# A change to a kernel

A Trainium2 kernel in raw Bass. Each change is traced through the code before it is run; then its result is given, and at the end why.

## The inputs

From the reference program:

~~~python
kernel_name = 'mk_adj_resnorm_d2_adj_r2_05a495'
~~~

The reference program's inputs, by name, type and shape:

~~~text
x: float32 [64, 128, 128]
adj: float32 [128, 128]
L0_gnn_Wg0: float32 [128, 128]
L0_gnn_bg0: float32 [128]
L0_gnn_Wg1: float32 [128, 128]
L0_gnn_bg1: float32 [128]
L0_gnn_Wih: float32 [4, 512, 128]
L0_gnn_Whh: float32 [4, 512, 128]
L0_gnn_bih: float32 [4, 512]
L0_gnn_bhh: float32 [4, 512]
L1_gnn_W1: float32 [256, 128]
L1_gnn_b1: float32 [256]
L1_gnn_g1: float32 [256]
L1_gnn_be1: float32 [256]
L1_gnn_W2: float32 [128, 256]
L1_gnn_b2: float32 [128]
L1_gnn_g2: float32 [128]
L1_gnn_be2: float32 [128]
~~~

## The kernel

This version passes the check below. Parts that the changes do not touch are left out, as marked.

~~~python
import concourse.bass as bass
from concourse import mybir
from concourse.alu_op_type import AluOpType as ALU
from contextlib import ExitStack
F32 = mybir.dt.float32
F32R = mybir.dt.float32r
ACT = mybir.ActivationFunctionType
AX = mybir.AxisListType
B, T, D = 64, 128, 128
HID = 256
HALVES = HID // D
GATES = 4
I, F, G, O = range(GATES)
SKIPS = 4
NB = 4
COLS = NB * T
SLOTS = 2
CHUNKS = B // NB
EPS = 1e-5
FUNCS = {I: ACT.Sigmoid, F: ACT.Sigmoid, G: ACT.Tanh, O: ACT.Sigmoid}
ROW_BIH, ROW_BHH = 0, SKIPS * GATES
ROW_BG0 = 2 * SKIPS * GATES
# ... lines 23 to 28 left out
NROWS = ROW_BE2 + 1
def lstm_plan(p):
    windows = T // p
    per_chunk = 8 if windows % 16 == 0 else 7
    return per_chunk, windows // (per_chunk * SLOTS)
def gates_of(step):
    return [I, G, O] if step == 0 else [I, G, F, O]
def need(engine, counter, value):
    if not (isinstance(value, int) and value <= 0):
        engine.wait_ge(counter, value)
def at_chunk(j, stage):
    c = j - stage
    return None if isinstance(c, int) and not 0 <= c < CHUNKS else c
def pipelined(engine, lag, unroll, iteration):
    first = -(-(lag + SLOTS) // unroll) * unroll
    for j in range(first):
        iteration(j, j % unroll)
    with engine.Fori(first, CHUNKS - unroll + 1, unroll) as j:
        for n in range(unroll):
            iteration(j + n, n)
    for j in range(CHUNKS, CHUNKS + lag):
        iteration(j, j % unroll)
def build(nc, x, adj, Wg0, bg0, Wg1, bg1, Wih, Whh, bih, bhh, W1, b1, g1, be1, W2, b2, g2, be2, out):
# ... lines 52 to 54 left out
    with kept:
        def sb(name, shape, dt=F32, where=kept):
            return where.enter_context(nc.sbuf_tensor(name, shape, dt))
        def sem(name):
            return kept.enter_context(nc.semaphore(name))
        H_hi = sb("H_hi", [128, T, B], F32R)
        H_lo = sb("H_lo", [128, T, B], F32R)
        ident = sb("ident", [128, 128])
# ... lines 63 to 67 left out
        bank = [kept.enter_context(nc.psum_tensor(f"bank{n}", [128, COLS], F32)) for n in range(8)]
# ... lines 69 to 78 left out
def first_gnn(nc, sb, sem, mem, bank, x_v, adj, Wg0, bg0, Wg1, bg1, Wih, Whh, bih, bhh, W1, b1, g1, be1,
# ... lines 80 to 82 left out
    NG = len(P1_GATES)
    def tile(name, shape, dt=F32):
        return sb(name, shape, dt, mem)
# ... lines 86 to 96 left out
    ones = tile("ones", [128, 128])
    agg_bias = tile("agg_bias", [128, 1, T])
    rows = tile("rows", [NROWS, D])
    w1_nat = tile("w1_nat", [128, HALVES, D])
    w2_nat = tile("w2_nat", [128, HALVES, D])
    GROUPS = [(0, 0)] + [(p, k) for p in range(1, SKIPS) for k in range(2)]
# ... lines 103 to 119 left out
    ones_made = sem("ones_made")
# ... lines 121 to 128 left out
    agg_made, agg_out = sem("agg_made"), sem("agg_out")
# ... lines 130 to 136 left out
    P_ADJ, P_ROWS, P_W, P_HAT, P_LSTM = 1, 2, 3, 4, 5
    LATE = {CHUNKS + k: (1 + 2 * k, 2 + 2 * k) for k in range(len(GROUPS) // 2)}
    def group_bank(n):
        return agg_bank if n and n % 2 == 0 else spare
    def by_gate(ap):
        return ap.rearrange("p (g d) -> p g d", g=GATES)
    with nc.Block() as block:
        @block.sync
        def _(sp):
            sp.dma_start(adj_sb[:, :], adj).then_inc(adj_in, 16)
            for k in range(SLOTS):
                sp.dma_start(xs[k][:, :, :], x_v[:, k * NB:(k + 1) * NB, :]).then_inc(x_in[k], 16)
            sp.dma_start(wg0[:, :], Wg0).then_inc(wg_in, 16)
            sp.dma_start(wg1[:, :], Wg1).then_inc(wg_in, 16)
            sp.dma_start(bg1_row[:, :], bg1.rearrange("(o d) -> o d", o=1)).then_inc(wg_in, 16)
            sp.dma_start(w1_nat[:, :, :], W1.rearrange("(n h) d -> h n d", n=HALVES)).then_inc(small_in, 16)
            sp.dma_start(w2_nat[:, :, :], W2.rearrange("o (n h) -> o n h", n=HALVES)).then_inc(small_in, 16)
            with sp.Fori(SLOTS, CHUNKS - SLOTS + 1, SLOTS) as c:
                for k in range(SLOTS):
                    sp.wait_ge(agg_made, c + (k - SLOTS + 1))
                    sp.dma_start(xs[k][:, :, :], x_v[:, bass.ds((c + k) * NB, NB), :]).then_inc(x_in[k], 16)
        @block.gpsimd
        def _(pool):
            nc.gpsimd.memset(ident[:, :], 0.0).then_inc(ident_zero, 1)
            nc.gpsimd.memset(ones[:, :], 1.0).then_inc(ones_made, 1)
            pool.wait_ge(ident_zero, 1)
            nc.gpsimd.affine_select(out=ident[:, :], in_=ident[:, :], compare_op=ALU.not_equal, fill=1.0, base=0,
                                    pattern=[[-1, 128]], channel_multiplier=1).then_inc(ident_made, 1)
        @block.tensor
        def _(pe):
            def weight_group(n):
                pe.wait_ge(w_in[n], 16)
                need(pe, prep_lo, n - 1)
                for g in range(GATES):
                    last = nc.tensor.transpose(group_bank(n)[:, g * D:(g + 1) * D], w_nat[n][:, g, :], ident[:, :])
                last.then_inc(prep_made, 1)
# ... lines 173 to 238 left out
        def _(act):
            for n, (p, k) in enumerate(GROUPS):
                if n == 1:
                    act.dma_start(rows[ROW_BIH:ROW_BHH, :], bih.rearrange("p (g h) -> (p g) h", g=GATES)).then_inc(rows_in, 16)
                    act.dma_start(rows[ROW_BHH:ROW_BG0, :], bhh.rearrange("p (g h) -> (p g) h", g=GATES)).then_inc(rows_in, 16)
                    for row, v, size in ((ROW_BG0, bg0, 1), (ROW_B1, b1, HALVES), (ROW_G1, g1, HALVES), (ROW_BE1, be1, HALVES),
                                         (ROW_B2, b2, 1), (ROW_G2, g2, 1), (ROW_BE2, be2, 1)):
                        act.dma_start(rows[row:row + size, :], v.rearrange("(n h) -> n h", n=size)).then_inc(rows_in, 16)
                act.dma_start(w_nat[n][:, :, :], (Wih, Whh)[k][p].rearrange("(g h) d -> h g d", g=GATES)).then_inc(w_in[n], 16)
            def weight_group(n):
                p, k = GROUPS[n]
                act.wait_ge(prep_made, P_LSTM + n)
                nc.scalar.copy(w_hi[p][k][:, :, :], by_gate(group_bank(n)[:, :])).then_inc(prep_hi, 1)
            def early(j):
                if j == 0:
                    act.wait_ge(dve_prep, 5)
                    nc.scalar.activation(degs[:, 6:7], degs[:, 4:5], ACT.Sqrt).then_inc(root_out, 1)
                if j == 1:
                    act.wait_ge(prep_made, P_W)
                    nc.scalar.copy(w1T[:, :, :], bank[2][:, 0:2 * D].rearrange("p (n d) -> p n d", n=HALVES))
                    nc.scalar.copy(w2T[:, :, :], bank[2][:, 2 * D:4 * D].rearrange("p (n d) -> p n d", n=HALVES)).then_inc(act_prep, 1)
                if j == 2:
                    weight_group(0)
            act.wait_ge(prep_made, P_ADJ)
            nc.scalar.copy(adjT[:, :], bank[0][:, 0:T]).then_inc(act_prep, 1)
            nc.scalar.copy(bg1_all[:, 0, :], bank[0][:, 128:256])
            nc.scalar.copy(a_normT[:, :], bank[0][:, 256:384]).then_inc(act_prep, 1)
            def iteration(j, n):
                lstm = at_chunk(j, CELL)
                if lstm is not None:
                    need(act, state_made, lstm)
                    for k, g in enumerate(P1_GATES):
                        act.wait_ge(gates_made, lstm * NG + (k + 1))
                        nc.scalar.activation(gate[g][:, :], gate_bank[g][:, :], FUNCS[g],
                                             bias=gate_bias[:, g:g + 1]).then_inc(gates_out, 1)
                c, k = at_chunk(j, H2), (n - H2) % SLOTS
                if c is not None:
                    act.wait_ge(h2_made, c + 1)
                    nc.scalar.activation(h2_hi[k][:, :], h2_bank[:, :], ACT.Relu).then_inc(h2_hi_out, 1)
                if lstm is not None:
                    act.wait_ge(cell_made, lstm + 1)
                    nc.scalar.activation(cell_tanh[:, :], cell[:, :], ACT.Tanh).then_inc(tanh_out, 1)
                c = at_chunk(j, H1)
                if c is not None:
                    act.wait_ge(pre1_out, c + 1)
                    nc.scalar.activation(h1[:, :, :], pre1[:, :, :], ACT.Relu).then_inc(h1_out, 1)
                c = at_chunk(j, AGG)
                if c is not None:
                    act.wait_ge(agg_made, c + 1)
                    nc.scalar.copy(agg[:, :], agg_bank[:, :]).then_inc(agg_out, 1)
                if isinstance(j, int):
                    early(j)
                    for n in LATE.get(j, ()):
                        weight_group(n)
            pipelined(act, CELL, SLOTS, iteration)
# ... lines 294 to 296 left out
            def step(ins):
                done[0] += 1
                ins.then_inc(dve_prep, 1)
                dve.wait_ge(dve_prep, done[0])
            def weight_group(n):
                p, k = GROUPS[n]
                dve.wait_ge(prep_hi, n + 1)
                nc.vector.tensor_tensor(w_lo[p][k][:, :, :], by_gate(group_bank(n)[:, :]), w_hi[p][k][:, :, :].bitcast(F32),
                                        ALU.subtract).then_inc(prep_lo, 1)
# ... lines 306 to 368 left out
def lstms(nc, sb, sem, mem, bank, H_hi, H_lo, gate_bias, w_hi, w_lo):
# ... lines 370 to 384 left out
    START = 2
# ... lines 386 to 392 left out
    def positions(buf, i, p, per_chunk, x, step):
        first = i * (SLOTS * per_chunk) + x * per_chunk
        grouped = buf[:, 0:T // p * p, :].rearrange("d (w s) b -> d w s b", s=p)
        return grouped[:, bass.ds(first, per_chunk), step, :]
    def earlier(i, p):
        covered, read = (SLOTS * lstm_plan(q)[0] * q for q in (p - 1, p))
        return i * (read // covered) + -(-read // covered)
    with nc.Block() as block:
        @block.gpsimd
        def _(pool):
            for counters in (gates_made, gates_out, cell_made, tanh_out, state_out, forgot, split):
                for x in range(SLOTS):
                    pool.sem_inc(counters[x], START)
        @block.tensor
        def _(pe):
            for p, per_chunk, iters, at, per in plan:
                n = per_chunk * B
                with pe.Fori(0, iters) as i:
                    if p > 2:
                        _, _, _, at0, per0 = plan[p - 3]
                        for y in range(SLOTS):
                            pe.wait_ge(state_out[y], earlier(i, p) * per0["steps"] + at0["steps"])
                    gate_no = 0
                    for step in range(p):
                        gates = gates_of(step)
                        for x in range(SLOTS):
                            pe.wait_ge(gates_out[x], i * per["gates"] + (at["gates"] + gate_no))
                            in_hi = positions(H_hi, i, p, per_chunk, x, step)
                            in_lo = positions(H_lo, i, p, per_chunk, x, step)
                            for g in gates:
                                ps = bank[x * GATES + g][:, 0:n]
                                nc.tensor.matmul(ps, w_hi[p - 1][0][:, g, :], in_hi, start=True, stop=False)
                                nc.tensor.matmul(ps, w_hi[p - 1][0][:, g, :], in_lo, start=False, stop=False)
                                last = nc.tensor.matmul(ps, w_lo[p - 1][0][:, g, :], in_hi, start=False, stop=step == 0)
                                if step == 0:
                                    last.then_inc(gates_made[x], 1)
                        if step > 0:
                            for x in range(SLOTS):
                                pe.wait_ge(state_out[x], i * per["steps"] + (at["steps"] + step))
                                for g in gates:
                                    ps = bank[x * GATES + g][:, 0:n]
                                    nc.tensor.matmul(ps, w_hi[p - 1][1][:, g, :], state_hi[x][:, 0:n], start=False, stop=False)
                                    nc.tensor.matmul(ps, w_hi[p - 1][1][:, g, :], state_lo[x][:, 0:n], start=False, stop=False)
                                    nc.tensor.matmul(ps, w_lo[p - 1][1][:, g, :], state_hi[x][:, 0:n],
                                                     start=False, stop=True).then_inc(gates_made[x], 1)
                        gate_no += len(gates)
        @block.scalar
        def _(act):
            for p, per_chunk, iters, at, per in plan:
                n = per_chunk * B
                def gate_functions(i, x, step, gate_no, which):
                    for k in which:
                        g, j = gates_of(step)[k], (p - 1) * GATES + gates_of(step)[k]
                        act.wait_ge(gates_made[x], i * per["gates"] + (at["gates"] + gate_no + k + 1))
                        nc.scalar.activation(act_sb[x][g][:, 0:n], bank[x * GATES + g][:, 0:n], FUNCS[g],
                                             bias=gate_bias[:, j:j + 1]).then_inc(gates_out[x], 1)
                def tanh_of_cell(i, x, step):
                    act.wait_ge(cell_made[x], i * per["steps"] + (at["steps"] + step + 1))
                    nc.scalar.activation(cell_tanh[x][:, 0:n], cell[x][:, 0:n], ACT.Tanh).then_inc(tanh_out[x], 1)
                with act.Fori(0, iters) as i:
                    gate_no = 0
                    for step in range(p):
                        count = len(gates_of(step))
                        for x in range(SLOTS):
                            if step == 0:
                                act.wait_ge(split[x], i * (2 * per["steps"]) + (2 * (at["steps"] - START) + START - 1))
                            gate_functions(i, x, step, gate_no, range(2))
                            if x > 0:
                                tanh_of_cell(i, x - 1, step)
                            gate_functions(i, x, step, gate_no, range(2, count))
                        tanh_of_cell(i, SLOTS - 1, step)
                        gate_no += count
        @block.vector
        def _(dve):
            base_forgot = START
            for p, per_chunk, iters, at, per in plan:
                n = per_chunk * B
                per_forgot = 2 * (p - 1)
                def cell_input(i, x, step, gate_no):
                    gate = act_sb[x]
                    dve.wait_ge(gates_out[x], i * per["gates"] + (at["gates"] + gate_no + 2))
                    target, counter = (cell[x], cell_made[x]) if step == 0 else (cell_in[x], forgot[x])
                    nc.vector.tensor_tensor(target[:, 0:n], gate[I][:, 0:n], gate[G][:, 0:n], ALU.mult).then_inc(counter, 1)
                def cell_update(i, x, step, gate_no):
                    gate = act_sb[x]
                    dve.wait_ge(gates_out[x], i * per["gates"] + (at["gates"] + gate_no + 3))
                    nc.vector.tensor_tensor(cell[x][:, 0:n], gate[F][:, 0:n], cell[x][:, 0:n], ALU.mult).then_inc(forgot[x], 1)
                    dve.wait_ge(forgot[x], i * per_forgot + (base_forgot + 2 * step))
                    nc.vector.tensor_tensor(cell[x][:, 0:n], cell[x][:, 0:n], cell_in[x][:, 0:n], ALU.add).then_inc(cell_made[x], 1)
                def new_state(i, x, step, gate_no):
                    dve.wait_ge(gates_out[x], i * per["gates"] + (at["gates"] + gate_no + len(gates_of(step))))
                    dve.wait_ge(tanh_out[x], i * per["steps"] + (at["steps"] + step + 1))
                    nc.vector.tensor_tensor(state[x][:, 0:n], act_sb[x][O][:, 0:n], cell_tanh[x][:, 0:n],
                                            ALU.mult).then_inc(split[x], 1)
                def split_state(i, x, step):
                    if step == p - 1:
                        to_hi = positions(H_hi, i, p, per_chunk, x, step)
                        to_lo = positions(H_lo, i, p, per_chunk, x, step)
                        st = state[x][:, 0:n].rearrange("p (w b) -> p w b", b=B)
                    else:
                        to_hi, to_lo, st = state_hi[x][:, 0:n], state_lo[x][:, 0:n], state[x][:, 0:n]
                    done = i * (2 * per["steps"]) + 2 * (at["steps"] - START + step) + START
                    dve.wait_ge(split[x], done + 1)
                    nc.vector.tensor_copy(to_hi, st).then_inc(split[x], 1)
                    dve.wait_ge(split[x], done + 2)
                    nc.vector.tensor_tensor(to_lo, st, to_hi.bitcast(F32), ALU.subtract).then_inc(state_out[x], 1)
                with dve.Fori(0, iters) as i:
                    gate_no = 0
                    for step in range(p):
                        for x in range(SLOTS):
                            cell_input(i, x, step, gate_no)
                            if x > 0:
                                new_state(i, x - 1, step, gate_no)
                            if step > 0:
                                cell_update(i, x, step, gate_no)
                            if x > 0:
                                split_state(i, x - 1, step)
                        new_state(i, SLOTS - 1, step, gate_no)
                        split_state(i, SLOTS - 1, step)
                        gate_no += len(gates_of(step))
                base_forgot += iters * per_forgot
def second_gnn(nc, sb, sem, mem, bank, x_v, out_v, H_hi, H_lo, ident, a_hatT, w1T, w2T, cols):
    x1 = sb("x1", [128, B, D])
    hid = [sb(f"hid{n}", [128, B * T]) for n in range(HALVES)]
    o_all = hid[0]
    RING = 4
    xr = [sb(f"xr{k}", [128, NB, D]) for k in range(SLOTS)]
    h_sum = [sb(f"h_sum{k}", [128, NB, T]) for k in range(SLOTS)]
    res = [sb(f"res{k}", [128, NB, D]) for k in range(SLOTS)]
    normed = [sb(f"normed{k}", [128, NB, D]) for k in range(RING)]
    hh = [sb(f"hh{k}", [128, HALVES, COLS]) for k in range(SLOTS)]
    agg = [hh[k][:, 0, :] for k in range(SLOTS)]
    y = h_sum
    st = [sb(f"st{k}", [128, NB, 6]) for k in range(SLOTS)]
    sums = [sb(f"sums{k}", [128, NB, 2]) for k in range(SLOTS)]
    diff, sqdiff, mean, var_sum, root, rstd, shift_row = (
        [sb(f"{n}{k}", [128, NB, 1]) for k in range(SLOTS)]
        for n in ("diff", "sqdiff", "mean", "var_sum", "root", "rstd", "shift_row"))
    eps = sb("eps", [128, 1])
    warm = sb("warm", [128, 1])
    bst = [sb(f"bst{n}", [128, CHUNKS, 6]) for n in range(3)]
    bmv = sb("bmv", [128, 3, 2])
    broot, brs, scale, mshift, shift = (sb(n, [128, 3, 1]) for n in ("broot", "brs", "scale", "mshift", "shift"))
    xr_in = [sem(f"xr_in{k}") for k in range(SLOTS)]
    stored = [sem(f"stored{k}") for k in range(RING)]
    eps_made, bn_root, bn_step, bn1_done, bn2_done = (sem(n) for n in ("eps_made", "bn_root", "bn_step", "bn1_done", "bn2_done"))
    hsum_out, hT_made, res_out = (sem(n) for n in ("hsum_out", "hT_made", "res_out"))
    x1_kept = [sem(f"x1_kept{k}") for k in range(SLOTS)]
    st_out, sums_out, sqdiff_out, var_out, root_out, rstd_out, shift_out, part_a, part_b = (
        sem(n) for n in ("st_out", "sums_out", "sqdiff_out", "var_out", "ln_root_out", "rstd_out", "shift_out", "part_a", "part_b"))
    agg_made, agg_out, hid_made, hid_out, bst_out = (sem(n) for n in ("agg2_made", "agg2_out", "hid_made", "hid_out", "bst_out"))
    hh_out, o_made, o_out, ost_out = (sem(n) for n in ("hh_out", "o_made", "o_out", "ost_out"))
    y_out, yT_made, res2_out = (sem(n) for n in ("y_out", "yT_made", "res2_out"))
    TURN, LN, LN_END, AGG, HIDDEN, STATS = range(6)
    def ln_start(dve, c, past, k):
        for b in range(NB):
            last = nc.vector.bn_stats(st[k][:, b, :], res[k][:, b, :])
        last.then_inc(st_out, 1)
        dve.wait_ge(st_out, c + (past + 1))
        nc.vector.tensor_tensor(sums[k][:, :, :], st[k][:, :, 1:3], st[k][:, :, 4:6], ALU.add)
        nc.vector.tensor_tensor(diff[k][:, :, 0], st[k][:, :, 1], st[k][:, :, 4], ALU.subtract).then_inc(sums_out, 1)
        dve.wait_ge(sums_out, c + (past + 1))
        nc.vector.tensor_scalar(mean[k][:, :, 0], sums[k][:, :, 0], 0.5, None, ALU.mult)
        nc.vector.scalar_tensor_tensor(out=sqdiff[k][:, :, 0], in0=diff[k][:, :, 0], scalar=D / 4, in1=diff[k][:, :, 0],
                                       op0=ALU.mult, op1=ALU.mult).then_inc(sqdiff_out, 1)
        dve.wait_ge(sqdiff_out, c + (past + 1))
        nc.vector.tensor_tensor(var_sum[k][:, :, 0], sqdiff[k][:, :, 0], sums[k][:, :, 1], ALU.add).then_inc(var_out, 1)
    def ln_root(act, c, past, k):
        act.wait_ge(var_out, c + (past + 1))
        nc.scalar.activation(root[k][:, :, 0], var_sum[k][:, :, 0], ACT.Sqrt, bias=eps[:, 0:1], scale=1.0 / D).then_inc(root_out, 1)
    def ln_scale(dve, c, past, k):
        dve.wait_ge(root_out, c + (past + 1))
        nc.vector.reciprocal(rstd[k][:, :, 0], root[k][:, :, 0]).then_inc(rstd_out, 1)
        dve.wait_ge(rstd_out, c + (past + 1))
        nc.vector.scalar_tensor_tensor(out=shift_row[k][:, :, 0], in0=mean[k][:, :, 0], scalar=-1.0, in1=rstd[k][:, :, 0],
                                       op0=ALU.mult, op1=ALU.mult).then_inc(shift_out, 1)
    def ln_by_act(act, c, past, k, target, batches):
        act.wait_ge(shift_out, c + (past + 1))
        for b in batches:
            last = nc.scalar.activation(target[:, b, :], res[k][:, b, :], ACT.Identity, bias=shift_row[k][:, b, :],
                                        scale=rstd[k][:, b, :])
        last.then_inc(part_a, 1)
    def ln_by_dve(k, target, batches):
        for b in batches:
            last = nc.vector.tensor_scalar(target[:, b, :], res[k][:, b, :], mean[k][:, b, 0:1], rstd[k][:, b, 0:1],
                                           ALU.subtract, ALU.mult)
        last.then_inc(part_b, 1)
    ACT1, DVE1 = range(0, 3), range(3, NB)
    ACT3, DVE3 = range(0, 3), range(3, NB)
    def batch_norm(dve, count, which, gain, bias, done):
        lo, hi = which[0], which[-1] + 1
        for n in which:
            last = nc.vector.bn_aggr(bmv[:, n, :], bst[n][:, :, :].rearrange("p c s -> p (c s)"))
        last.then_inc(bn_step, 1)
        dve.wait_ge(bn_root, count // 4 + 1)
        nc.vector.reciprocal(brs[:, lo:hi, 0], broot[:, lo:hi, 0]).then_inc(bn_step, 1)
        dve.wait_ge(bn_step, count + 2)
        nc.vector.tensor_tensor(scale[:, lo:hi, 0], brs[:, lo:hi, 0], gain, ALU.mult).then_inc(bn_step, 1)
        dve.wait_ge(bn_step, count + 3)
        nc.vector.tensor_tensor(mshift[:, lo:hi, 0], bmv[:, lo:hi, 0], scale[:, lo:hi, 0], ALU.mult).then_inc(bn_step, 1)
        dve.wait_ge(bn_step, count + 4)
        nc.vector.tensor_tensor(shift[:, lo:hi, 0], bias, mshift[:, lo:hi, 0], ALU.subtract).then_inc(done, 1)
    def columns(c):
        return bass.ds(c * COLS, COLS)
    def batches_of(c):
        return bass.ds(c * NB, NB)
    with nc.Block() as block:
        @block.sync
        def _(sp):
            def keep(c, k):
                sp.wait_ge(part_a, c + 1)
                sp.wait_ge(part_b, c + 1)
                sp.dma_start(x1[:, batches_of(c), :], normed[k][:, :, :]).then_inc(x1_kept[k], 16)
            for k in range(SLOTS):
                sp.dma_start(xr[k][:, :, :], x_v[:, k * NB:(k + 1) * NB, :]).then_inc(xr_in[k], 16)
            with sp.Fori(SLOTS, CHUNKS - SLOTS + 1, SLOTS) as c:
                for k in range(SLOTS):
                    sp.wait_ge(res_out, c + (k - SLOTS + 1))
                    sp.dma_start(xr[k][:, :, :], x_v[:, batches_of(c + k), :]).then_inc(xr_in[k], 16)
                    keep(c + (k - SLOTS), k)
            for c in range(CHUNKS - SLOTS, CHUNKS):
                keep(c, c % SLOTS)
            with sp.Fori(0, CHUNKS - RING + 1, RING) as c:
                for k in range(RING):
                    sp.wait_ge(part_a, c + (CHUNKS + k + 1))
                    sp.wait_ge(part_b, c + (CHUNKS + k + 1))
                    sp.dma_start(out_v[:, batches_of(c + k), :], normed[k][:, :, :]).then_inc(stored[k], 16)
            for k in range(RING):
                sp.wait_ge(stored[k], 16 * (CHUNKS // RING) + 16)
        @block.gpsimd
        def _(pool):
            for k in range(RING):
                pool.sem_inc(stored[k], 16)
            nc.gpsimd.memset(eps[:, :], EPS).then_inc(eps_made, 1)
            def sum_parts(c, n):
                k = n % SLOTS
                need(pool, hT_made, c + (1 - SLOTS))
                nc.gpsimd.tensor_tensor(h_sum[k][:, :, :].rearrange("p b t -> p t b"), H_hi[:, :, batches_of(c)].bitcast(F32),
                                        H_lo[:, :, batches_of(c)].bitcast(F32), ALU.add).then_inc(hsum_out, 1)
            pipelined(pool, 0, SLOTS, sum_parts)
        @block.tensor
        def _(pe):
            def first_pass(j, n):
                c, k = at_chunk(j, AGG), (n - AGG) % SLOTS
                if c is not None:
                    pe.wait_ge(part_a, c + 1)
                    pe.wait_ge(part_b, c + 1)
                    need(pe, agg_out, c + (1 - SLOTS))
                    for b in range(NB):
                        last = nc.tensor.matmul(bank[2 + k][:, b * T:(b + 1) * T], normed[k][:, b, :], a_hatT[:, :], start=True, stop=True)
                    last.then_inc(agg_made, 1)
                c, k = at_chunk(j, HIDDEN), (n - HIDDEN) % SLOTS
                if c is not None:
                    pe.wait_ge(agg_out, c + 1)
                    need(pe, hid_out, c + (1 - SLOTS))
                    for h in range(HALVES):
                        last = nc.tensor.matmul(bank[4 + 2 * k + h][:, :], w1T[:, h, :], agg[k], start=True, stop=True)
                    last.then_inc(hid_made, 1)
                c, k = at_chunk(j, TURN), (n - TURN) % SLOTS
                if c is not None:
                    pe.wait_ge(hsum_out, c + 1)
                    need(pe, res_out, c + (1 - SLOTS))
                    for b in range(NB):
                        last = nc.tensor.transpose(bank[k][:, b * D:(b + 1) * D], h_sum[k][:, b, :], ident[:, :])
                    last.then_inc(hT_made, 1)
            def second_pass(c, n):
                k = n % SLOTS
                pe.wait_ge(hh_out, c + 1)
                need(pe, o_out, c + (1 - SLOTS))
                for h in range(HALVES):
                    last = nc.tensor.matmul(bank[k][:, :], w2T[:, h, :], hh[k][:, h, :], start=h == 0, stop=h == HALVES - 1)
                last.then_inc(o_made, 1)
            def third_pass(c, n):
                k = n % SLOTS
                pe.wait_ge(y_out, c + 1)
                need(pe, res2_out, c + (1 - SLOTS))
                for b in range(NB):
                    last = nc.tensor.transpose(bank[2 + k][:, b * D:(b + 1) * D], y[k][:, b, :], ident[:, :])
                last.then_inc(yT_made, 1)
            pipelined(pe, HIDDEN, SLOTS, first_pass)
            pipelined(pe, 0, SLOTS, second_pass)
            pipelined(pe, 0, SLOTS, third_pass)
        @block.scalar
        def _(act):
            act.wait_ge(eps_made, 1)
            nc.scalar.activation(warm[:, :], eps[:, :], ACT.Sqrt)
            def first_pass(j, n):
                c, k = at_chunk(j, AGG), (n - AGG) % SLOTS
                if c is not None:
                    act.wait_ge(agg_made, c + 1)
                    nc.scalar.copy(agg[k], bank[2 + k][:, :]).then_inc(agg_out, 1)
                c, k = at_chunk(j, LN_END), (n - LN_END) % SLOTS
                if c is not None:
                    ln_by_act(act, c, 0, k, normed[k], ACT1)
                c, k = at_chunk(j, HIDDEN), (n - HIDDEN) % SLOTS
                if c is not None:
                    act.wait_ge(hid_made, c + 1)
                    for h in range(HALVES):
                        last = nc.scalar.activation(hid[h][:, columns(c)], bank[4 + 2 * k + h][:, :],
                                                    ACT.Identity, bias=cols[:, ROW_B1 + h:ROW_B1 + h + 1])
                    last.then_inc(hid_out, 1)
                c, k = at_chunk(j, LN), (n - LN) % SLOTS
                if c is not None:
                    ln_root(act, c, 0, k)
            def second_pass(c, n):
                k = n % SLOTS
                need(act, o_made, c + (1 - SLOTS))
                for h in range(HALVES):
                    last = nc.scalar.activation(hh[k][:, h, :], hid[h][:, columns(c)],
                                                ACT.Relu, bias=shift[:, h, :], scale=scale[:, h, :])
                last.then_inc(hh_out, 1)
            def third_pass(j, n):
                c, k = at_chunk(j, TURN), (n - TURN) % SLOTS
                if c is not None:
                    need(act, yT_made, c + (1 - SLOTS))
                    nc.scalar.activation(y[k][:, :, :].rearrange("p b t -> p (b t)"), o_all[:, columns(c)],
                                         ACT.Identity, bias=shift[:, 2, :], scale=scale[:, 2, :]).then_inc(y_out, 1)
                c, k, ring = at_chunk(j, LN_END), (n - LN_END) % SLOTS, (n - LN_END) % RING
                if c is not None:
                    ln_by_act(act, c, CHUNKS, k, normed[ring], ACT3)
                c, k = at_chunk(j, LN), (n - LN) % SLOTS
                if c is not None:
                    ln_root(act, c, CHUNKS, k)
            pipelined(act, HIDDEN, SLOTS, first_pass)
            act.wait_ge(bn_step, 1)
            nc.scalar.activation(broot[:, 0:2, 0], bmv[:, 0:2, 1], ACT.Sqrt, bias=eps[:, 0:1]).then_inc(bn_root, 1)
            act.wait_ge(bn1_done, 1)
            pipelined(act, 0, SLOTS, second_pass)
            act.wait_ge(bn_step, 5)
            nc.scalar.activation(broot[:, 2:3, 0], bmv[:, 2:3, 1], ACT.Sqrt, bias=eps[:, 0:1]).then_inc(bn_root, 1)
            act.wait_ge(bn2_done, 1)
            pipelined(act, LN_END, RING, third_pass)
        @block.vector
        def _(dve):
            def first_pass(j, n):
                c, k = at_chunk(j, LN), (n - LN) % SLOTS
                if c is not None:
                    dve.wait_ge(hT_made, c + 1)
                    dve.wait_ge(xr_in[k], (c - k) * (16 // SLOTS) + 16)
                    need(dve, part_a, c + (1 - SLOTS))
                    nc.vector.tensor_tensor(res[k][:, :, :], bank[k][:, :].rearrange("p (b d) -> p b d", b=NB),
                                            xr[k][:, :, :], ALU.add).then_inc(res_out, 1)
                c, k = at_chunk(j, LN_END), (n - LN_END) % SLOTS
                if c is not None:
                    need(dve, x1_kept[k], (c - k) * (16 // SLOTS))
                    need(dve, agg_made, c + (1 - SLOTS))
                    ln_scale(dve, c, 0, k)
                    ln_by_dve(k, normed[k], DVE1)
                c, k = at_chunk(j, LN), (n - LN) % SLOTS
                if c is not None:
                    dve.wait_ge(res_out, c + 1)
                    ln_start(dve, c, 0, k)
                c = at_chunk(j, STATS)
                if c is not None:
                    dve.wait_ge(hid_out, c + 1)
                    for h in range(HALVES):
                        last = nc.vector.bn_stats(bst[h][:, bass.ds(c, 1), :].rearrange("p c s -> p (c s)"), hid[h][:, columns(c)])
                    last.then_inc(bst_out, 1)
            def second_pass(c, n):
                k = n % SLOTS
                dve.wait_ge(o_made, c + 1)
                nc.vector.tensor_scalar(o_all[:, columns(c)], bank[k][:, :], cols[:, ROW_B2:ROW_B2 + 1], None, ALU.add).then_inc(o_out, 1)
                dve.wait_ge(o_out, c + 1)
                nc.vector.bn_stats(bst[2][:, bass.ds(c, 1), :].rearrange("p c s -> p (c s)"), o_all[:, columns(c)]).then_inc(ost_out, 1)
            def third_pass(j, n):
                c, k = at_chunk(j, LN), (n - LN) % SLOTS
                if c is not None:
                    dve.wait_ge(yT_made, c + 1)
                    need(dve, part_a, c + (CHUNKS + 1 - SLOTS))
                    nc.vector.tensor_tensor(res[k][:, :, :], bank[2 + k][:, :].rearrange("p (b d) -> p b d", b=NB),
                                            x1[:, batches_of(c), :], ALU.add).then_inc(res2_out, 1)
                c, k, ring = at_chunk(j, LN_END), (n - LN_END) % SLOTS, (n - LN_END) % RING
                if c is not None:
                    dve.wait_ge(stored[ring], (c - ring) * (16 // RING) + 16)
                    ln_scale(dve, c, CHUNKS, k)
                    ln_by_dve(k, normed[ring], DVE3)
                c, k = at_chunk(j, LN), (n - LN) % SLOTS
                if c is not None:
                    dve.wait_ge(res2_out, c + 1)
                    ln_start(dve, c, CHUNKS, k)
            pipelined(dve, STATS, SLOTS, first_pass)
            dve.wait_ge(bst_out, CHUNKS)
            batch_norm(dve, 0, [0, 1], cols[:, ROW_G1:ROW_G1 + 2], cols[:, ROW_BE1:ROW_BE1 + 2], bn1_done)
            pipelined(dve, 0, SLOTS, second_pass)
            dve.wait_ge(ost_out, CHUNKS)
            batch_norm(dve, 4, [2], cols[:, ROW_G2:ROW_G2 + 1], cols[:, ROW_BE2:ROW_BE2 + 1], bn2_done)
            for k in range(SLOTS):
                dve.wait_ge(x1_kept[k], 16 * (CHUNKS // SLOTS))
            pipelined(dve, LN_END, RING, third_pass)
_INS = ["x", "adj", "L0_gnn_Wg0", "L0_gnn_bg0", "L0_gnn_Wg1", "L0_gnn_bg1", "L0_gnn_Wih", "L0_gnn_Whh", "L0_gnn_bih",
        "L0_gnn_bhh", "L1_gnn_W1", "L1_gnn_b1", "L1_gnn_g1", "L1_gnn_be1", "L1_gnn_W2", "L1_gnn_b2", "L1_gnn_g2",
        "L1_gnn_be2"]
def kernel(**inputs):
# ... lines 786 to 791 left out
    for name in _INS:
        a = _np.ascontiguousarray(inputs[name])
        arrays[f"in_{name}_dram"] = a
        args.append(nc.dram_tensor(f"in_{name}_dram", a.shape, _mybir.dt.from_np(a.dtype), kind="ExternalInput").ap())
    args.append(nc.dram_tensor("out_dram", (B, T, D), _mybir.dt.float32, kind="ExternalOutput").ap())
# ... lines 797 to 800 left out
~~~

## The check

Each version is built for the chip and then run in the instruction-level simulator with its race detector on. The run must end, and the outputs must be finite and agree with the reference within bounds. A version can fail by a data race, a semaphore race, a deadlock, NaN or inf, wrong values, a read of memory that it has not written, or a refusal by the build. The simulator fills memory that was never written with NaN and refuses most reads of bytes that still belong to an earlier tile. The race detector takes semaphore waits and drains, with what follows from them, as order. Queue order serves between TensorE's matmuls and transposes, except in the row-tile case below; on another engine it does not order a compute instruction's write after an earlier compute instruction's read, whatever the distance. It also counts as data races, when nothing orders them, two engines on one PSUM bank and 32-partition quadrant, reads included; two matmuls from different row tiles of one tiling mode into one bank and quadrant; and two Pool instructions in which different Q7 cores both read or both write the same 16 partitions, the cores being counted from each operand's start partition. A wait on an engine's compute instruction covers its earlier compute instructions. Most reads of SBUF or PSUM bytes last written under another tensor's name are refused, padding included.

## Change 1, to the kernel above

~~~diff
--- before.py
+++ after.py
@@ -522,19 +522,23 @@
     normed = [sb(f"normed{k}", [128, NB, D]) for k in range(RING)]
     hh = [sb(f"hh{k}", [128, HALVES, COLS]) for k in range(SLOTS)]
     agg = [hh[k][:, 0, :] for k in range(SLOTS)]
-    y = h_sum
-    st = [sb(f"st{k}", [128, NB, 6]) for k in range(SLOTS)]
-    sums = [sb(f"sums{k}", [128, NB, 2]) for k in range(SLOTS)]
+    x1_plus = h_sum
+    st = [sb(f"st{k}", [128, NB, 6]) for k in range(RING)]
+    sums = [sb(f"sums{k}", [128, NB, 2]) for k in range(RING)]
     diff, sqdiff, mean, var_sum, root, rstd, shift_row = (
-        [sb(f"{n}{k}", [128, NB, 1]) for k in range(SLOTS)]
+        [sb(f"{n}{k}", [128, NB, 1]) for k in range(RING)]
         for n in ("diff", "sqdiff", "mean", "var_sum", "root", "rstd", "shift_row"))
     eps = sb("eps", [128, 1])
     warm = sb("warm", [128, 1])
+    ones = sb("ones2", [128, 128])
+    diag_scale, diag_shift = sb("diag_scale", [128, D]), sb("diag_shift", [128, D])
+    shift_all = sb("shift_all", [128, 1, D])
     bst = [sb(f"bst{n}", [128, CHUNKS, 6]) for n in range(3)]
     bmv = sb("bmv", [128, 3, 2])
     broot, brs, scale, mshift, shift = (sb(n, [128, 3, 1]) for n in ("broot", "brs", "scale", "mshift", "shift"))
     xr_in = [sem(f"xr_in{k}") for k in range(SLOTS)]
     stored = [sem(f"stored{k}") for k in range(RING)]
+    ones_made = sem("ones2_made")
     eps_made, bn_root, bn_step, bn1_done, bn2_done = (sem(n) for n in ("eps_made", "bn_root", "bn_step", "bn1_done", "bn2_done"))
     hsum_out, hT_made, res_out = (sem(n) for n in ("hsum_out", "hT_made", "res_out"))
     x1_kept = [sem(f"x1_kept{k}") for k in range(SLOTS)]
@@ -542,41 +546,53 @@
         sem(n) for n in ("st_out", "sums_out", "sqdiff_out", "var_out", "ln_root_out", "rstd_out", "shift_out", "part_a", "part_b"))
     agg_made, agg_out, hid_made, hid_out, bst_out = (sem(n) for n in ("agg2_made", "agg2_out", "hid_made", "hid_out", "bst_out"))
     hh_out, o_made, o_out, ost_out = (sem(n) for n in ("hh_out", "o_made", "o_out", "ost_out"))
-    y_out, yT_made, res2_out = (sem(n) for n in ("y_out", "yT_made", "res2_out"))
+    diags_made, shift_all_made, shift_all_out, plus_out, mix_made = (
+        sem(n) for n in ("diags_made", "shift_all_made", "shift_all_out", "plus_out", "mix_made"))
     TURN, LN, LN_END, AGG, HIDDEN, STATS = range(6)
-    def ln_start(dve, c, past, k):
+    MIX, START, END_DVE, END_ACT = range(4)
+    def ln_stats(dve, c, past, k, rows):
         for b in range(NB):
-            last = nc.vector.bn_stats(st[k][:, b, :], res[k][:, b, :])
+            last = nc.vector.bn_stats(st[k][:, b, :], rows(b))
         last.then_inc(st_out, 1)
+    def ln_sums(dve, c, past, k):
         dve.wait_ge(st_out, c + (past + 1))
         nc.vector.tensor_tensor(sums[k][:, :, :], st[k][:, :, 1:3], st[k][:, :, 4:6], ALU.add)
         nc.vector.tensor_tensor(diff[k][:, :, 0], st[k][:, :, 1], st[k][:, :, 4], ALU.subtract).then_inc(sums_out, 1)
+    def ln_mean(dve, c, past, k):
         dve.wait_ge(sums_out, c + (past + 1))
         nc.vector.tensor_scalar(mean[k][:, :, 0], sums[k][:, :, 0], 0.5, None, ALU.mult)
         nc.vector.scalar_tensor_tensor(out=sqdiff[k][:, :, 0], in0=diff[k][:, :, 0], scalar=D / 4, in1=diff[k][:, :, 0],
                                        op0=ALU.mult, op1=ALU.mult).then_inc(sqdiff_out, 1)
+    def ln_var(dve, c, past, k):
         dve.wait_ge(sqdiff_out, c + (past + 1))
         nc.vector.tensor_tensor(var_sum[k][:, :, 0], sqdiff[k][:, :, 0], sums[k][:, :, 1], ALU.add).then_inc(var_out, 1)
     def ln_root(act, c, past, k):
         act.wait_ge(var_out, c + (past + 1))
         nc.scalar.activation(root[k][:, :, 0], var_sum[k][:, :, 0], ACT.Sqrt, bias=eps[:, 0:1], scale=1.0 / D).then_inc(root_out, 1)
-    def ln_scale(dve, c, past, k):
+    def ln_rstd(dve, c, past, k):
         dve.wait_ge(root_out, c + (past + 1))
         nc.vector.reciprocal(rstd[k][:, :, 0], root[k][:, :, 0]).then_inc(rstd_out, 1)
+    def ln_shift(dve, c, past, k):
         dve.wait_ge(rstd_out, c + (past + 1))
         nc.vector.scalar_tensor_tensor(out=shift_row[k][:, :, 0], in0=mean[k][:, :, 0], scalar=-1.0, in1=rstd[k][:, :, 0],
                                        op0=ALU.mult, op1=ALU.mult).then_inc(shift_out, 1)
-    def ln_by_act(act, c, past, k, target, batches):
+    def ln_by_act(act, c, past, k, rows, target, batches):
         act.wait_ge(shift_out, c + (past + 1))
         for b in batches:
-            last = nc.scalar.activation(target[:, b, :], res[k][:, b, :], ACT.Identity, bias=shift_row[k][:, b, :],
+            last = nc.scalar.activation(target[:, b, :], rows(b), ACT.Identity, bias=shift_row[k][:, b, :],
                                         scale=rstd[k][:, b, :])
         last.then_inc(part_a, 1)
-    def ln_by_dve(k, target, batches):
+    def ln_by_dve(k, rows, target, batches):
         for b in batches:
-            last = nc.vector.tensor_scalar(target[:, b, :], res[k][:, b, :], mean[k][:, b, 0:1], rstd[k][:, b, 0:1],
+            last = nc.vector.tensor_scalar(target[:, b, :], rows(b), mean[k][:, b, 0:1], rstd[k][:, b, 0:1],
                                            ALU.subtract, ALU.mult)
         last.then_inc(part_b, 1)
+    def res_rows(k):
+        return lambda b: res[k][:, b, :]
+    def mix_bank(ring):
+        return bank[RING + ring]
+    def mix_rows(ring):
+        return lambda b: mix_bank(ring)[:, b * D:(b + 1) * D]
     ACT1, DVE1 = range(0, 3), range(3, NB)
     ACT3, DVE3 = range(0, 3), range(3, NB)
     def batch_norm(dve, count, which, gain, bias, done):
@@ -624,12 +640,23 @@
             for k in range(RING):
                 pool.sem_inc(stored[k], 16)
             nc.gpsimd.memset(eps[:, :], EPS).then_inc(eps_made, 1)
+            nc.gpsimd.memset(ones[:, :], 1.0).then_inc(ones_made, 1)
             def sum_parts(c, n):
                 k = n % SLOTS
                 need(pool, hT_made, c + (1 - SLOTS))
                 nc.gpsimd.tensor_tensor(h_sum[k][:, :, :].rearrange("p b t -> p t b"), H_hi[:, :, batches_of(c)].bitcast(F32),
                                         H_lo[:, :, batches_of(c)].bitcast(F32), ALU.add).then_inc(hsum_out, 1)
+            def plus_shift(c, n):
+                k = n % SLOTS
+                need(pool, mix_made, c + (1 - SLOTS))
+                nc.gpsimd.tensor_tensor(x1_plus[k][:, :, :], x1[:, batches_of(c), :],
+                                        shift_all[:, :, :].to_broadcast([128, NB, D]), ALU.add).then_inc(plus_out, 1)
             pipelined(pool, 0, SLOTS, sum_parts)
+            pool.wait_ge(hT_made, CHUNKS)
+            for k in range(SLOTS):
+                pool.wait_ge(x1_kept[k], 16 * (CHUNKS // SLOTS))
+            pool.wait_ge(shift_all_out, 1)
+            pipelined(pool, 0, SLOTS, plus_shift)
         @block.tensor
         def _(pe):
             def first_pass(j, n):
@@ -662,16 +689,22 @@
                 for h in range(HALVES):
                     last = nc.tensor.matmul(bank[k][:, :], w2T[:, h, :], hh[k][:, h, :], start=h == 0, stop=h == HALVES - 1)
                 last.then_inc(o_made, 1)
-            def third_pass(c, n):
-                k = n % SLOTS
-                pe.wait_ge(y_out, c + 1)
-                need(pe, res2_out, c + (1 - SLOTS))
+            def third_pass(c):
+                ring, k = c % RING, c % SLOTS
+                need(pe, part_a, c + (CHUNKS + 1 - RING))
+                need(pe, part_b, c + (CHUNKS + 1 - RING))
                 for b in range(NB):
-                    last = nc.tensor.transpose(bank[2 + k][:, b * D:(b + 1) * D], y[k][:, b, :], ident[:, :])
-                last.then_inc(yT_made, 1)
+                    nc.tensor.matmul(mix_rows(ring)(b), o_all[:, c * COLS + b * T:c * COLS + (b + 1) * T], diag_scale[:, :], start=b == 0, stop=False)
+                pe.wait_ge(plus_out, c + 1)
+                nc.tensor.matmul(mix_bank(ring)[:, :], ident[:, :], x1_plus[k][:, :, :].rearrange("p b d -> p (b d)"),
+                                 start=False, stop=True).then_inc(mix_made, 1)
             pipelined(pe, HIDDEN, SLOTS, first_pass)
             pipelined(pe, 0, SLOTS, second_pass)
-            pipelined(pe, 0, SLOTS, third_pass)
+            pe.wait_ge(ones_made, 1)
+            pe.wait_ge(diags_made, 1)
+            nc.tensor.matmul(bank[2][:, 0:D], ones[:, :], diag_shift[:, :], start=True, stop=True).then_inc(shift_all_made, 1)
+            for c in range(CHUNKS):
+                third_pass(c)
         @block.scalar
         def _(act):
             act.wait_ge(eps_made, 1)
@@ -683,7 +716,10 @@
                     nc.scalar.copy(agg[k], bank[2 + k][:, :]).then_inc(agg_out, 1)
                 c, k = at_chunk(j, LN_END), (n - LN_END) % SLOTS
                 if c is not None:
-                    ln_by_act(act, c, 0, k, normed[k], ACT1)
+                    ln_by_act(act, c, 0, k, res_rows(k), normed[k], ACT1)
+                c, k = at_chunk(j, LN), (n - LN) % SLOTS
+                if c is not None:
+                    ln_root(act, c, 0, k)
                 c, k = at_chunk(j, HIDDEN), (n - HIDDEN) % SLOTS
                 if c is not None:
                     act.wait_ge(hid_made, c + 1)
@@ -691,9 +727,6 @@
                         last = nc.scalar.activation(hid[h][:, columns(c)], bank[4 + 2 * k + h][:, :],
                                                     ACT.Identity, bias=cols[:, ROW_B1 + h:ROW_B1 + h + 1])
                     last.then_inc(hid_out, 1)
-                c, k = at_chunk(j, LN), (n - LN) % SLOTS
-                if c is not None:
-                    ln_root(act, c, 0, k)
             def second_pass(c, n):
                 k = n % SLOTS
                 need(act, o_made, c + (1 - SLOTS))
@@ -702,17 +735,12 @@
                                                 ACT.Relu, bias=shift[:, h, :], scale=scale[:, h, :])
                 last.then_inc(hh_out, 1)
             def third_pass(j, n):
-                c, k = at_chunk(j, TURN), (n - TURN) % SLOTS
-                if c is not None:
-                    need(act, yT_made, c + (1 - SLOTS))
-                    nc.scalar.activation(y[k][:, :, :].rearrange("p b t -> p (b t)"), o_all[:, columns(c)],
-                                         ACT.Identity, bias=shift[:, 2, :], scale=scale[:, 2, :]).then_inc(y_out, 1)
-                c, k, ring = at_chunk(j, LN_END), (n - LN_END) % SLOTS, (n - LN_END) % RING
-                if c is not None:
-                    ln_by_act(act, c, CHUNKS, k, normed[ring], ACT3)
-                c, k = at_chunk(j, LN), (n - LN) % SLOTS
-                if c is not None:
-                    ln_root(act, c, CHUNKS, k)
+                c, ring = at_chunk(j, END_ACT), (n - END_ACT) % RING
+                if c is not None:
+                    ln_by_act(act, c, CHUNKS, ring, mix_rows(ring), normed[ring], ACT3)
+                c, ring = at_chunk(j, START), (n - START) % RING
+                if c is not None:
+                    ln_root(act, c, CHUNKS, ring)
             pipelined(act, HIDDEN, SLOTS, first_pass)
             act.wait_ge(bn_step, 1)
             nc.scalar.activation(broot[:, 0:2, 0], bmv[:, 0:2, 1], ACT.Sqrt, bias=eps[:, 0:1]).then_inc(bn_root, 1)
@@ -720,34 +748,44 @@
             pipelined(act, 0, SLOTS, second_pass)
             act.wait_ge(bn_step, 5)
             nc.scalar.activation(broot[:, 2:3, 0], bmv[:, 2:3, 1], ACT.Sqrt, bias=eps[:, 0:1]).then_inc(bn_root, 1)
-            act.wait_ge(bn2_done, 1)
-            pipelined(act, LN_END, RING, third_pass)
+            act.wait_ge(shift_all_made, 1)
+            nc.scalar.copy(shift_all[:, 0, :], bank[2][:, 0:D]).then_inc(shift_all_out, 1)
+            pipelined(act, END_ACT, RING, third_pass)
         @block.vector
         def _(dve):
             def first_pass(j, n):
-                c, k = at_chunk(j, LN), (n - LN) % SLOTS
-                if c is not None:
-                    dve.wait_ge(hT_made, c + 1)
-                    dve.wait_ge(xr_in[k], (c - k) * (16 // SLOTS) + 16)
-                    need(dve, part_a, c + (1 - SLOTS))
+                start, k = at_chunk(j, LN), (n - LN) % SLOTS
+                end, e = at_chunk(j, LN_END), (n - LN_END) % SLOTS
+                stats = at_chunk(j, STATS)
+                def hidden_stats(h):
+                    if stats is not None:
+                        ins = nc.vector.bn_stats(bst[h][:, bass.ds(stats, 1), :].rearrange("p c s -> p (c s)"), hid[h][:, columns(stats)])
+                        if h == HALVES - 1:
+                            ins.then_inc(bst_out, 1)
+                if stats is not None:
+                    dve.wait_ge(hid_out, stats + 1)
+                hidden_stats(0)
+                if end is not None:
+                    need(dve, x1_kept[e], (end - e) * (16 // SLOTS))
+                    need(dve, agg_made, end + (1 - SLOTS))
+                    ln_rstd(dve, end, 0, e)
+                if start is not None:
+                    dve.wait_ge(hT_made, start + 1)
+                    dve.wait_ge(xr_in[k], (start - k) * (16 // SLOTS) + 16)
+                    need(dve, part_a, start + (1 - SLOTS))
                     nc.vector.tensor_tensor(res[k][:, :, :], bank[k][:, :].rearrange("p (b d) -> p b d", b=NB),
                                             xr[k][:, :, :], ALU.add).then_inc(res_out, 1)
-                c, k = at_chunk(j, LN_END), (n - LN_END) % SLOTS
-                if c is not None:
-                    need(dve, x1_kept[k], (c - k) * (16 // SLOTS))
-                    need(dve, agg_made, c + (1 - SLOTS))
-                    ln_scale(dve, c, 0, k)
-                    ln_by_dve(k, normed[k], DVE1)
-                c, k = at_chunk(j, LN), (n - LN) % SLOTS
-                if c is not None:
-                    dve.wait_ge(res_out, c + 1)
-                    ln_start(dve, c, 0, k)
-                c = at_chunk(j, STATS)
-                if c is not None:
-                    dve.wait_ge(hid_out, c + 1)
-                    for h in range(HALVES):
-                        last = nc.vector.bn_stats(bst[h][:, bass.ds(c, 1), :].rearrange("p c s -> p (c s)"), hid[h][:, columns(c)])
-                    last.then_inc(bst_out, 1)
+                if end is not None:
+                    ln_shift(dve, end, 0, e)
+                    ln_by_dve(e, res_rows(e), normed[e], DVE1)
+                if start is not None:
+                    dve.wait_ge(res_out, start + 1)
+                    ln_stats(dve, start, 0, k, res_rows(k))
+                    ln_sums(dve, start, 0, k)
+                hidden_stats(1)
+                if start is not None:
+                    ln_mean(dve, start, 0, k)
+                    ln_var(dve, start, 0, k)
             def second_pass(c, n):
                 k = n % SLOTS
                 dve.wait_ge(o_made, c + 1)
@@ -755,30 +793,36 @@
                 dve.wait_ge(o_out, c + 1)
                 nc.vector.bn_stats(bst[2][:, bass.ds(c, 1), :].rearrange("p c s -> p (c s)"), o_all[:, columns(c)]).then_inc(ost_out, 1)
             def third_pass(j, n):
-                c, k = at_chunk(j, LN), (n - LN) % SLOTS
-                if c is not None:
-                    dve.wait_ge(yT_made, c + 1)
-                    need(dve, part_a, c + (CHUNKS + 1 - SLOTS))
-                    nc.vector.tensor_tensor(res[k][:, :, :], bank[2 + k][:, :].rearrange("p (b d) -> p b d", b=NB),
-                                            x1[:, batches_of(c), :], ALU.add).then_inc(res2_out, 1)
-                c, k, ring = at_chunk(j, LN_END), (n - LN_END) % SLOTS, (n - LN_END) % RING
-                if c is not None:
-                    dve.wait_ge(stored[ring], (c - ring) * (16 // RING) + 16)
-                    ln_scale(dve, c, CHUNKS, k)
-                    ln_by_dve(k, normed[ring], DVE3)
-                c, k = at_chunk(j, LN), (n - LN) % SLOTS
-                if c is not None:
-                    dve.wait_ge(res2_out, c + 1)
-                    ln_start(dve, c, CHUNKS, k)
+                start, k = at_chunk(j, START), (n - START) % RING
+                end, e = at_chunk(j, END_DVE), (n - END_DVE) % RING
+                if start is not None:
+                    dve.wait_ge(mix_made, start + 1)
+                    ln_stats(dve, start, CHUNKS, k, mix_rows(k))
+                if end is not None:
+                    ln_rstd(dve, end, CHUNKS, e)
+                if start is not None:
+                    ln_sums(dve, start, CHUNKS, k)
+                if end is not None:
+                    dve.wait_ge(stored[e], (end - e) * (16 // RING) + 16)
+                    ln_shift(dve, end, CHUNKS, e)
+                if start is not None:
+                    ln_mean(dve, start, CHUNKS, k)
+                if end is not None:
+                    ln_by_dve(e, mix_rows(e), normed[e], DVE3)
+                if start is not None:
+                    ln_var(dve, start, CHUNKS, k)
             pipelined(dve, STATS, SLOTS, first_pass)
             dve.wait_ge(bst_out, CHUNKS)
             batch_norm(dve, 0, [0, 1], cols[:, ROW_G1:ROW_G1 + 2], cols[:, ROW_BE1:ROW_BE1 + 2], bn1_done)
             pipelined(dve, 0, SLOTS, second_pass)
             dve.wait_ge(ost_out, CHUNKS)
             batch_norm(dve, 4, [2], cols[:, ROW_G2:ROW_G2 + 1], cols[:, ROW_BE2:ROW_BE2 + 1], bn2_done)
+            dve.wait_ge(bn2_done, 1)
+            nc.vector.tensor_scalar(diag_scale[:, :], ident[:, :], scale[:, 2, :], None, ALU.mult)
+            nc.vector.tensor_scalar(diag_shift[:, :], ident[:, :], shift[:, 2, :], None, ALU.mult).then_inc(diags_made, 1)
             for k in range(SLOTS):
                 dve.wait_ge(x1_kept[k], 16 * (CHUNKS // SLOTS))
-            pipelined(dve, LN_END, RING, third_pass)
+            pipelined(dve, END_DVE, RING, third_pass)
 _INS = ["x", "adj", "L0_gnn_Wg0", "L0_gnn_bg0", "L0_gnn_Wg1", "L0_gnn_bg1", "L0_gnn_Wih", "L0_gnn_Whh", "L0_gnn_bih",
         "L0_gnn_bhh", "L1_gnn_W1", "L1_gnn_b1", "L1_gnn_g1", "L1_gnn_be1", "L1_gnn_W2", "L1_gnn_b2", "L1_gnn_g2",
         "L1_gnn_be2"]
~~~

### Trace

1. Hunks in order.
- Allocation: `y` becomes `x1_plus` (alias of `h_sum`); `st`, `sums` and the row statistics grow to RING = 4 slots; new `ones2`, `diag_scale`, `diag_shift`, `shift_all`.
- New semaphore `ones2_made`.
- `y_out`, `yT_made`, `res2_out` go; `diags_made`, `shift_all_made`, `shift_all_out`, `plus_out`, `mix_made` come; `MIX, START, END_DVE, END_ACT` = 0, 1, 2, 3; `ln_start` and `ln_scale` are split; `rows(b)` selects the source; `mix_bank(ring)` = `bank[4 + ring]`.
- GpSimd: memset of `ones`, new loop `plus_shift`.
- TensorE: third pass becomes five matmuls into `bank[4..7]`; one matmul into `bank[2][:, 0:D]`.
- ScalarE first pass: `ln_root` moves ahead of the `hid` activations (two hunks).
- ScalarE third pass: reads `mix_rows(ring)` at lag 3; the wait on `bn2_done` goes; copy into `shift_all`.
- VectorE first pass reordered; third pass reads `mix_rows`; the two diagonals are built.

2. Space. In build only `H_hi`, `H_lo` and `ident` are printed, so the total cannot be formed. New tiles add 4 × 512 bytes, plus 2 extra slots of small statistics.

3. Diagonals and `shift_all`. `dve.wait_ge(bn2_done, 1)` precedes the reads of `scale[:, 2, :]` and `shift[:, 2, :]`; `diags_made` sits on the second `tensor_scalar` and covers the first. TensorE waits on `ones_made` and `diags_made`. Is `bank[2]` free? Its last reader is ScalarE's `agg` copy; TensorE passed `agg_out >= 16` at HIDDEN for c = 15. ScalarE waits on `shift_all_made`, GpSimd on `shift_all_out`. The chain is complete.

4. Values. `ones.T @ diag_shift` gives `shift[d]` on every row. `o_all[:, block].T @ diag_scale` gives `o[d, t] * scale[d]` at [t, d]. The identity matmul adds `x1 + shift`. This equals the old transposed `y` plus `x1`.

5. Accumulation flags. `start=b == 0` clears the written bits of the whole bank; b = 1, 2, 3 write disjoint columns 128..511 and overwrite; the last matmul covers 512 columns and adds. The Trainium skill, "PSUM — Partial Sum Buffer", lists this idiom, with the warning that the columns be disjoint, which they are. All operands are fp32, 512 columns fit one bank.

6. `plus_shift`. Operands `x1`, `shift_all`, `x1_plus` are SBUF and start at partition 0, so each Q7 core keeps its own 16 partitions. The last readers of `h_sum` are the transposes, covered by `pool.wait_ge(hT_made, CHUNKS)`. `x1` is covered by `x1_kept >= 128`. Slot reuse: c = 2 waits `mix_made >= 1`, the matmul that read slot 0; c = 15 waits `>= 14`, chunk 13, slot 1. No gap.

7. Bank reuse on TensorE. c = 0 waits `part_a`, `part_b >= 13`, long met; the first-pass reader of `bank[4..7]` is the `hid` activation, and TensorE passed `hh_out >= 16`, a later ScalarE instruction. c = 4 waits `>= 17`, chunk 0 of this pass; c = 15 waits `>= 28`, chunk 11, ring 3. VectorE's `bn_stats` of chunk c − 4 precedes its `part_b` instruction. Writes against reads are ordered.

8. First-pass reorder. VectorE at j now waits `hid_out >= j − 4` first; ScalarE gives it in its trip j − 1, after `ln_root(j − 2)`, which needs `var_out` from VectorE's trip j − 1. That resolves. `ln_rstd(end)` overwrites `rstd[e]` after `agg_made >= end − 1`, which followed `part_a` and `part_b` of chunk end − 2. `ln_root(c)` overwrites `root[k]` after `var_out >= c + 1`, later on VectorE than the reciprocal of c − 2. `mean[k]` is written after `sums_out`, covering the earlier `ln_shift` and `ln_by_dve`. `bst_out` is on h = 1 and covers h = 0. Order holds.

9. Loop shapes. VectorE: lag 2, unroll 4, `first` = 4. ScalarE: lag 3, `first` = 8, Fori over 8..15, tail 16..18; at j = 8 the chunks are 5 and 7, ring (0 − 3) % 4 = 1 = 5 % 4. The indices agree.

10. Deadlock? ScalarE trip j: `ln_by_act(j − 3)` needs `shift_out` from VectorE trip j − 1; `ln_root(j − 1)` needs `var_out` from VectorE trip j. VectorE trip j needs `root_out` of chunk j − 2 (ScalarE trip j − 1) and `mix_made >= j`, whose matmul needs parts of chunk j − 5. `stored[e]` for end = 4 needs 32, the store of chunk 0, after ScalarE trip 3. Every wait points backwards.

11. The normalising reads. Before, both engines read `res[k]` in SBUF. Now `ln_by_act(..., mix_rows(ring), normed[ring], ACT3)` reads columns 0..383 and `ln_by_dve(e, mix_rows(e), normed[e], DVE3)` reads columns 384..511 of the same bank, all 128 partitions. Are they ordered? Chunk 0, `bank[4]`: VectorE trip j = 2 issues `ln_stats(1)`, `ln_rstd(0)`, `ln_sums(1)`, `ln_shift(0)` (`shift_out` = 17), `ln_mean(1)`, `ln_by_dve(0)` (`part_b` = 17), `ln_var(1)` (`var_out` = 18). ScalarE reads `bank[4]` in trip j = 3 after `act.wait_ge(shift_out, 17)`, which alone precedes `ln_by_dve(0)` and does not cover it.

12. The lag supplies another wait. ScalarE's trip j = 2 ends in `ln_root(1)` with `act.wait_ge(var_out, 1 + 17)` = 18. That increment is on `ln_var(1)`, issued after `ln_by_dve(0)` on VectorE, and a wait on an engine's compute instruction covers its earlier compute instructions. So chunk 0 is ordered: VectorE reads first. Chunk 7: ScalarE trip 9 waits `var_out >= 25` (`ln_var(8)`, after `ln_by_dve(7)`), then reads in trip 10. Chunk 14: ScalarE trip 16 runs `ln_root(15)`, `var_out >= 32`, after `ln_by_dve(14)` in VectorE trip 16. Ordered too.

13. The last chunk. Chunk 15, ring 3, `bank[7]`. VectorE trip j = 17: `start` = 16 is None, so only `ln_rstd(15)`, `ln_shift(15)` (`shift_out` = 32) and `ln_by_dve(15)` are issued. ScalarE trip 17: `at_chunk(17, START)` is None, so no `ln_root` and no `var_out` wait. ScalarE trip 18 waits only `shift_out >= 32` and reads `bank[7][:, 0:128]` onward. VectorE's read of `bank[7][:, 384:512]` follows the incrementing instruction, and nothing waits on `part_b` in ScalarE, nor on `part_a` in VectorE. Both reads are released by the same instruction. The Trainium skill, "PSUM — Partial Sum Buffer", states that two engines on one bank and quadrant collide, read against read and at disjoint columns included; the check counts it as a race.

14. Remaining places. `normed[ring]`: ScalarE's write follows `shift_out`, and `dve.wait_ge(stored[e], ...)` now stands before `ln_shift`. Statistics slot reuse: `ln_rstd(c)` follows `mix_made >= c + 2`, past `part_a` of chunk c − 3, so c − 4 is done. Same-engine reuse four trips apart is covered by the intervening waits. The removed `bn2_done` wait on ScalarE guarded reads that no longer exist.

15. Forecast. One fault is found, and it lacks an ordering on every schedule: the ScalarE and VectorE reads of `bank[7]` for chunk 15. Chunks 0 to 14 are closed by the `var_out` wait in `ln_root`. No earlier fault shows in the printed lines, so the run should be stopped by a PSUM bank race at the tail of the third pass.

Verdict before the run: it fails with a data race (chance of passing: 7 in 100).

### Result

The version failed with a data race.

~~~text
PsumBankConflict: PSUM bank conflict (core 0): Activation READ(bank7) and the earlier DVE READ(bank7) both use PSUM bank 7, partitions 0-31, and nothing orders them: the earlier instruction is DVE instruction #873 and engine Activation is only synchronized with DVE instructions through #872.
Prior Instruction I-3702 : DVE TensorScalarPtr out=[dt.float32@normed3_set+384:[[512, 128], [1, 128]]] in=[dt.float32@bank7_set+384:[[512, 128], [1, 128]], dt.float32@mean3_set+3:[[4, 128], [1, 1]], dt.float32@rstd3_set+3:[[4, 128], [1, 1]]] op0=AluOpType.subtract reverse0=False op1=AluOpType.mult reverse1=False apply_transpose=False is_tensor_scalar_addr=False is_scalar_tensor_tensor=False is_tensor_tensor_scan=False negate_second_output=False  update:S[part_b]++1
Current Instruction I-3113 : ACT Activation wait:S[shift_out]>=32 out=[dt.float32@normed3_set:[[512, 128], [1, 128]]] in=[dt.float32@bank7_set:[[512, 128], [1, 128]], dt.float32@shift_row3_set:[[4, 128], [1, 1]], dt.float32@rstd3_set:[[4, 128], [1, 1]], 0] func=ActivationFunctionType.Identity 
~~~

## Trying a fix

Step 13 found it: DVE instruction #873 is chunk 15's `ln_by_dve` read of `bank7` from column 384, raising `part_b`. Activation's first read waits only `shift_out` >= 32, which covers DVE through #872. ScalarE must wait for `part_b` of the same chunk.

~~~diff
--- before.py
+++ after.py
@@ -738,4 +738,5 @@
                 c, ring = at_chunk(j, END_ACT), (n - END_ACT) % RING
                 if c is not None:
+                    act.wait_ge(part_b, c + (CHUNKS + 1))
                     ln_by_act(act, c, CHUNKS, ring, mix_rows(ring), normed[ring], ACT3)
                 c, ring = at_chunk(j, START), (n - START) % RING
~~~

For chunk 15 the wait is `part_b` >= 32, the count of 16 first-pass and 16 third-pass increments, so ScalarE reads `bank[7]` after VectorE. VectorE's `ln_by_dve(c)` never waits on `part_a` of chunk c and runs in trip c + 2, before ScalarE's trip c + 3, so no cycle arises. No space is added. A fault hidden behind this tail race or in an unprinted line remains the main risk. Chance of passing: 92 in 100.

The patched version passed the check.

The patched version passed in the simulator; it was not run on a chip. The patch cures the fault: for chunk 15, VectorE's read must end before ScalarE's begins. It gives up only the overlap of the two reads of chunk 15's bank. For chunks 0 to 14 the new wait repeats order that `ln_root` already gave. The pass also shows that no second fault that the check can find was hidden behind the first.

## Why change 1 failed

The rule that decides the case is that the check counts two engines on one PSUM bank and quadrant as a race when nothing orders them, reads included. Before the change both normalising reads took `res[k]` in SBUF, where these two readers need no order. For the other chunks the order came from the next chunk's `ln_root`; chunk 15 has no next chunk.

A chip could be harmed (not run): the Trainium skill, "PSUM — Partial Sum Buffer", states that overlapping ScalarE and VectorE reads of one bank and quadrant raise `PSUM_COLLISION` and mostly return wrong data. VectorE's read is the next instruction in its own queue after the increment that releases ScalarE. ScalarE has to finish chunk 14's three activations first, so whether the two reads overlap depends on timing.

The trace in hindsight. The forecast was right, and step 13 decided it. Step 12 explains why no earlier chunk was reported; its values 18, 25 and 32 recount correctly. Three remarks are inexact, without effect on the verdict. Step 13 says that one instruction releases both reads, but VectorE's read waits on no semaphore and only comes next in its queue. Its remark that nothing in VectorE waits on `part_a` holds for the third pass but not for the first, since VectorE's first pass has `need(dve, part_a, start + (1 - SLOTS))`. Step 14 says that `ln_rstd(c)` follows `mix_made >= c + 2`, which fails for c = 15, since `start` is None in VectorE trip 17; the wait of trip 16, `mix_made >= 16`, is past the parts of chunk 11 = c - 4, so the conclusion stands. Step 2 left the space total open because allocations in build are not printed; the run reached the third pass, so the build accepted it. The patched version differs by one wait, so the simulator found nothing further in the places of steps 3 to 10 and 14. The trace named no second fault.

To carry over. When a change moves an operand shared by ScalarE and VectorE from SBUF into one PSUM bank and quadrant, find the wait that orders the two reads for every chunk. Where that order comes from a wait belonging to the next chunk's stage, follow the last chunk through the tail trips, since no next chunk supplies that wait.
